# Expert stage of the GNN+MoE kernel: second expert product moved to split float32r, weight and hidden buffers and the engine hand-offs rearranged

A Trainium2 kernel in raw Bass, reviewed for correctness before it was run.

## The reference

~~~python
import numpy as np
import jax
import jax.numpy as jnp
def _softmax(x, axis=-1):
    return jax.nn.softmax(x, axis=axis)
def _gelu(x):
    return jax.nn.gelu(x, approximate=True)
def _silu(x):
    return jax.nn.silu(x)
def _sigmoid(x):
    return jax.nn.sigmoid(x)
def _layernorm(x, axis=-1, eps=1e-05):
    m = jnp.mean(x, axis=axis, keepdims=True)
    v = jnp.var(x, axis=axis, keepdims=True)
    return (x - m) / jnp.sqrt(v + eps)
def _scatter_add(tgt, idx, src, axis=0):
    return tgt.at[idx].add(src)
def _segment_sum(src, seg, n):
    return jax.ops.segment_sum(src, seg, n)
kernel_name = 'mk_gnn_ffn_d1_gnn_r8_13c8d2'
def setup_inputs(seed: int=0):
    np.random.seed(seed)
    _w = jnp.asarray
    def _rec_inputs():
        import jax
        import jax.numpy as jnp
        _gk = jax.random.key(seed)
        x = -0.0006008 + 1.001 * jax.random.normal(jax.random.fold_in(_gk, 1), (6250, 256), jnp.float32)
        src = jax.random.randint(jax.random.fold_in(_gk, 2), (100000,), 0, 6250, jnp.int32)
        dst = jnp.minimum((6250 * jax.random.uniform(jax.random.fold_in(_gk, 3), (100000,)) ** 2.0).astype(jnp.int32), 49999)
        _o = jnp.argsort(dst, stable=True)
        src = src[_o]
        dst = dst[_o]
        return (x, src, dst)
    x, src, dst = _rec_inputs()
    def _L0_gnn_setup():
        import jax, jax.numpy as jnp
        import numpy as np
        N = 1250
        E = 40000
        D = 256
        key = jax.random.key(seed)
        ks = jax.random.split(key, 10)
        s = 1.0 / np.sqrt(D)
        return {'x0': jax.random.normal(ks[0], (N, D), jnp.float32), 'edge_index': jax.random.randint(ks[1], (2, E), 0, N, jnp.int32), 'W1': jax.random.normal(ks[2], (D, D), jnp.float32) * s, 'b1': jax.random.normal(ks[3], (D,), jnp.float32) * s, 'W2': jax.random.normal(ks[4], (D, D), jnp.float32) * s, 'b2': jax.random.normal(ks[5], (D,), jnp.float32) * s, 'wa1': jax.random.normal(ks[6], (D,), jnp.float32) * s, 'ba1': jax.random.normal(ks[7], (1,), jnp.float32) * s, 'wa2': jax.random.normal(ks[8], (D,), jnp.float32) * s, 'ba2': jax.random.normal(ks[9], (1,), jnp.float32) * s}
    _L0_gnn_all = _L0_gnn_setup()
    _L0_gnn_in = {k: v for k, v in _L0_gnn_all.items() if k in ('W1', 'b1', 'W2', 'b2', 'wa1', 'ba1', 'wa2', 'ba2')}
    del _L0_gnn_all
    def _L0_ffn_setup():
        import jax, jax.numpy as jnp
        import numpy as np
        TOP_K = 2
        key = jax.random.key(seed)
        ks = jax.random.split(key, 4)
        B, L, D, H, E = (8, 512, 256, 1024, 8)
        s = 0.02
        return {'x': jax.random.normal(ks[0], (B, L, D), jnp.float32), 'Wg': jax.random.normal(ks[1], (D, E), jnp.float32) * s, 'bg': jnp.zeros((E,), jnp.float32), 'W1': jax.random.normal(ks[2], (E, D, H), jnp.float32) * s, 'b1': jnp.zeros((E, H), jnp.float32), 'W2': jax.random.normal(ks[3], (E, H, D), jnp.float32) * s, 'b2': jnp.zeros((E, D), jnp.float32)}
    _L0_ffn_all = _L0_ffn_setup()
    _L0_ffn_in = {k: v for k, v in _L0_ffn_all.items() if k in ('Wg', 'bg', 'W1', 'b1', 'W2', 'b2')}
    del _L0_ffn_all
    return {'x': x, 'src': src, 'dst': dst, 'L0_gnn_W1': _L0_gnn_in['W1'], 'L0_gnn_b1': _L0_gnn_in['b1'], 'L0_gnn_W2': _L0_gnn_in['W2'], 'L0_gnn_b2': _L0_gnn_in['b2'], 'L0_gnn_wa1': _L0_gnn_in['wa1'], 'L0_gnn_ba1': _L0_gnn_in['ba1'], 'L0_gnn_wa2': _L0_gnn_in['wa2'], 'L0_gnn_ba2': _L0_gnn_in['ba2'], 'L0_ffn_Wg': _L0_ffn_in['Wg'], 'L0_ffn_bg': _L0_ffn_in['bg'], 'L0_ffn_W1': _L0_ffn_in['W1'], 'L0_ffn_b1': _L0_ffn_in['b1'], 'L0_ffn_W2': _L0_ffn_in['W2'], 'L0_ffn_b2': _L0_ffn_in['b2']}
def reference(x, src, dst, L0_gnn_W1, L0_gnn_b1, L0_gnn_W2, L0_gnn_b2, L0_gnn_wa1, L0_gnn_ba1, L0_gnn_wa2, L0_gnn_ba2, L0_ffn_Wg, L0_ffn_bg, L0_ffn_W1, L0_ffn_b1, L0_ffn_W2, L0_ffn_b2):
    import jax
    import jax.numpy as jnp
    def _L0_gnn_ref(x0, edge_index, W1, b1, W2, b2, wa1, ba1, wa2, ba2):
        import jax, jax.numpy as jnp
        import numpy as np
        N = 1250
        E = 40000
        D = 256
        n = x0.shape[0]
        leaky = lambda v: jax.nn.leaky_relu(v, 0.2)
        x0_i = leaky(x0 @ W1 + b1)
        x0_j = leaky(x0 @ W2 + b2)
        a1 = x0_i @ wa1 + ba1[0]
        a2 = x0_j @ wa2 + ba2[0]
        row, col = (edge_index[0], edge_index[1])
        att = jax.nn.sigmoid(a1[row] + a2[col])
        msg = att[:, None] * x0_j[col]
        out = jax.ops.segment_sum(msg, row, num_segments=n)
        return out + x0
    def _L0_ffn_ref(x, Wg, bg, W1, b1, W2, b2):
        import jax, jax.numpy as jnp
        import numpy as np
        TOP_K = 2
        B, L, D = x.shape
        E = W1.shape[0]
        xf = x.reshape(-1, D)
        gate_logits = xf @ Wg + bg
        top_w, top_i = jax.lax.top_k(gate_logits, TOP_K)
        top_w = jax.nn.softmax(top_w, axis=-1)
        w_dense = jnp.sum(jax.nn.one_hot(top_i, E, dtype=xf.dtype) * top_w[..., None], axis=1)
        out = jnp.zeros_like(xf)
        for e in range(E):
            h = jax.nn.gelu(xf @ W1[e] + b1[e], approximate=False)
            out = out + w_dense[:, e:e + 1] * (h @ W2[e] + b2[e])
        return out.reshape(B, L, D)
    edge_index = jnp.stack([src, dst])
    x = x + _L0_gnn_ref(_layernorm(x, axis=-1), edge_index, L0_gnn_W1, L0_gnn_b1, L0_gnn_W2, L0_gnn_b2, L0_gnn_wa1, L0_gnn_ba1, L0_gnn_wa2, L0_gnn_ba2)
    x = x + _L0_ffn_ref(_layernorm(x, axis=-1)[None], L0_ffn_Wg, L0_ffn_bg, L0_ffn_W1, L0_ffn_b1, L0_ffn_W2, L0_ffn_b2)[0]
    return x
_drawn_inputs = setup_inputs
def setup_inputs(seed=0):
    import zlib
    import numpy as np
    out = dict(_drawn_inputs(seed))
    spreads = {'L0_ffn_bg': (0.0, 0.697), 'L0_ffn_b1': (0.0, 0.8), 'L0_ffn_b2': (0.0, 0.486)}
    factors = {'L0_gnn_b1': 6.461, 'L0_ffn_W1': 3.17, 'L0_ffn_W2': 2.947}
    for name, (base, spread) in spreads.items():
        noise = np.random.default_rng([zlib.crc32(name.encode()), seed]).standard_normal(out[name].shape)
        drawn = base * np.exp(spread * noise) if base else spread * noise
        out[name] = jnp.asarray(drawn.astype(out[name].dtype))
    for name, factor in factors.items():
        out[name] = (out[name] * factor).astype(out[name].dtype)
    return out
~~~

## The kernel before

This version passed the check below.

Parts that the change does not touch are left out, as marked.

~~~python
from contextlib import ExitStack
import concourse.bass as bass
from concourse import mybir
ALU = mybir.AluOpType
ACT = mybir.ActivationFunctionType
AX_X = mybir.AxisListType.X
F32 = mybir.dt.float32
F32R = mybir.dt.float32r
F16 = mybir.dt.float16
BF16 = mybir.dt.bfloat16
I32 = mybir.dt.int32
U16 = mybir.dt.uint16
U32 = mybir.dt.uint32
P = 128
EPS = 1e-5
SLOPE = 0.2
TOP_K = 2
TURN = 10
BACKS = 8
FFN_ROWS = 256
SLOTS = 3
RUN = 2 * SLOTS
GROUP = 8
BODY = 16
QUARTER = 4
QUARTERS = BODY // QUARTER
SLOTS_G = 8
LEAD = 4
SORTS_PER_BODY = 2
PERIOD = BODY // SORTS_PER_BODY
def ceil_div(a, b):
    return -(-a // b)
def gnn_moe_kernel(nc, x, src, dst, g_w1, g_b1, g_w2, g_b2, wa1, ba1, wa2, ba2,
                   w_gate, b_gate, f_w1, f_b1, f_w2, f_b2, out):
    N, D = x.shape
    (E,) = src.shape
    X, _, H = f_w1.shape
    KD, KH = D // P, H // P
    REAL = ceil_div(N, P)
    LAST = N - (REAL - 1) * P
    NB = ceil_div(REAL, 2) * 2
    EC = ceil_div(E, P)
    FULL = E // P
    CENTRE = 1 << 15
    TAIL = E - FULL * P
    COLS = ceil_div(EC, GROUP) * GROUP
    def tiles_for(cols):
        return (cols * P + REAL * (P - 1)) // P
    WA = 368
    WB = COLS - WA
    WB_REAL = EC - WA
    TA = ceil_div(tiles_for(WA), BODY) * BODY
    TB = ceil_div(tiles_for(WB_REAL), BODY) * BODY
    TMAX = max(TA, TB)
    SORT_BODIES = WB // GROUP // SORTS_PER_BODY
    assert WB % (GROUP * SORTS_PER_BODY) == 0 and SORT_BODIES <= TA // BODY
    assert TB % 2 == 0 and TB // 2 <= 512 and TA <= 512 and max(WA, WB) <= 512
    PARTS = ((0, WA, TA), (WA, WB, TB))
    CUTS = (((0, TA),), ((0, TB // 2), (TB // 2, TB)))
    FT = (TOP_K * N + X * (FFN_ROWS - 1)) // FFN_ROWS
    DEAD = 1 << 14
    ROW = D + 1
    table = nc.dram_tensor("table", (NB * P, ROW), F32).ap()
    xs = nc.dram_tensor("xs", (FT * FFN_ROWS, D), F32).ap()
    os = nc.dram_tensor("os", (FT * FFN_ROWS, D), F32).ap()
    with ExitStack() as ctx:
        def sb(name, shape, dt=F32):
            return ctx.enter_context(nc.sbuf_tensor(name, shape, dt))
        def sem(name):
            return ctx.enter_context(nc.semaphore(name))
        banks = [ctx.enter_context(nc.psum_tensor(f"bank{i}", [P, 512], F32)) for i in range(8)]
# ... lines 72 to 92 left out
        wk = [sb(f"wk{k}", [P, NB]) for k in range(TOP_K)]
        idx = [sb(f"idx{k}", [P, NB]) for k in range(TOP_K)]
        eh = [sb(f"eh{k}", [P, X, NB]) for k in range(TOP_K)]
        ehs = sb("ehs", [P, X, NB])
        esc = sb("esc", [P, X, NB])
        valid = sb("valid", [P, NB])
        etot = sb("etot", [P, X])
        et = sb("et", [P, 6, X])
        eti = sb("eti", [P, X], I32)
        posk_f = sb("posk_f", [P, NB])
        posk = sb("posk", [P, NB, TOP_K], I32)
        placesk = sb("placesk", [P, 4, TOP_K], I32)
        ecmp = sb("ecmp", [P, FT, X])
        esum = sb("esum", [P, FT])
        expert = sb("expert", [P, FT], I32)
        fresh = sb("fresh", [P, 2, FT], I32)
        edges = ctx.enter_context(ExitStack())
        def sbe(name, shape, dt=F32):
            return edges.enter_context(nc.sbuf_tensor(name, shape, dt))
        part = [dict(
            sender=sbe(f"sender{n}", [P, t + BODY], I32), receiver=sbe(f"receiver{n}", [P, t]),
            block=sbe(f"block{n}", [P, t], I32)) for n, (_, _, t) in enumerate(PARTS)]
        a1row = sbe("a1row", [P, NB, P])
        ring = sbe("ring", [P, BODY, ROW])
        gate = sbe("gate", [P, SLOTS_G, P])
        lhs = sbe("lhs", [P, SLOTS_G, P])
        places = sbe("places", [P, QUARTERS, QUARTER], I32)
        ringflat = ring[:, :, :].rearrange("p a b -> p (a b)")
        zeros = ringflat[:, 0:4 * D]
        yn = ringflat[:, 0:8 * D].rearrange("p (a b) -> p a b", a=8)
        ynT = gate[:, 0:4, :]
        ARENA = 18448
# ... lines 125 to 196 left out
        def flat(ap):
            return ap.rearrange("p a b -> p (a b)")
        s_dummy = sem("carries_pool_waits")
        s_dve = sem("carries_dve_waits")
        s_pe = sem("carries_pe_waits")
# ... lines 202 to 206 left out
        XG = [0, 12, 24, 36, REAL - 1]
# ... lines 208 to 239 left out
        def set_tables(pool):
            numbers = carry_i
            nc.gpsimd.iota(numbers, [[1, COLS]], base=0, channel_multiplier=0).then_inc(s_iota, 1)
            pool.wait_ge(s_iota, 1)
            nc.gpsimd.tensor_copy(row_f[:, :], numbers[:, 0:TMAX])
            nc.gpsimd.tensor_copy(iota_16[:, :], numbers[:, 0:TMAX]).then_inc(s_iota, 1)
            for n, (_, _, t) in enumerate(PARTS):
                nc.gpsimd.memset(part[n]["sender"][:, t:t + BODY], 0)
            for tile in (first_rows, below[:, :], below16, ident[:, :], valid[:, :]):
                nc.gpsimd.memset(tile, 1.0)
            nc.gpsimd.memset(sel, 1.0).then_inc(s_iota, 1)
            pool.wait_ge(s_iota, 3)
            nc.gpsimd.affine_select(out=first_rows, in_=first_rows, pattern=[[0, P]], base=REAL - 1,
# ... lines 253 to 262 left out
            nc.gpsimd.tensor_copy(iota_m, numbers[:, 0:P].unsqueeze(2).to_broadcast([P, P, GROUP]))
            nc.gpsimd.tensor_copy(iota_1[:, :], numbers[:, 1:P + 1]).then_inc(s_iota, 1)
        s_mask = sem("mask_ready")
        s_counted = sem("mask_counted")
# ... lines 267 to 291 left out
        RANK_CUTS = ((0, WA), (WA, COLS))
# ... lines 293 to 311 left out
        with nc.Block() as block:
            @block.gpsimd
            def _(pool):
                set_tables(pool)
                pool.sem_inc(s_acc, 2)
                with pool.Fori(0, NB // 2) as b_2:
                    b = b_2 * 2
                    for u in range(2):
                        pool.wait_ge(s_xn, b + (u + 1))
                        a = acc[:, bass.ds(b + u, 1), :].rearrange("p b d -> p (b d)")
                        nc.gpsimd.tensor_tensor(a, a, xn[:, u, :], ALU.add).then_inc(s_acc, 1)
            @block.vector
            def _(dve):
# ... lines 325 to 384 left out
                def take(k, slot):
# ... lines 386 to 388 left out
                    for c, (a, z) in enumerate(RANK_CUTS):
                        last = nc.vector.copy_predicated(pos_f[:, a:z], mask[slot][:, a:z].bitcast(U16),
                                                         banks[2 + 2 * slot + c][:, 0:z - a])
                    last.then_inc(s_ranked, 1)
                    dve.wait_ge(s_ranked, k + 2)
                def rows(b, u):
                    dve.wait_ge(s_fifth, b + (u + 1))
                    dve.wait_ge(s_dot, b + (u + 1))
# ... lines 397 to 399 left out
                    for side in range(2):
                        last = nc.vector.tensor_tensor_reduce(out=junk[:, u, side, :], in0=xij[:, u, side, 0:D],
                                                              in1=wa[:, side, :], scale=1.0, scalar=ba[:, side:side + 1],
                                                              op0=ALU.mult, op1=ALU.add, accum_out=xij[:, u, side, D:ROW])
                    last.then_inc(s_leaky, 1)
                    dve.wait_ge(s_leaky, b * 2 + (2 * u + 2))
                    dve.wait_ge(s_a1b, b + (u + 1))
                    nc.vector.tensor_scalar(a1diag[:, u, :], ident[:, :], xij[:, u, 1, D:ROW], None,
                                            ALU.mult).then_inc(s_xij, 1)
                def turn(b, last=False):
                    for u in range(2):
                        take(b + (u + 1), u)
# ... lines 412 to 426 left out
            def _(act):
# ... lines 428 to 433 left out
                def normalize(b, u):
                    act.wait_ge(s_acc, b + (u + 1))
                    act.wait_ge(s_xnT, b + (u + 1))
                    nc.scalar.activation(xn[:, u, :], flat(acc[:, bass.ds(b + u, 1), :]), ACT.Identity,
                                         scale=rstd[:, bass.ds(b + u, 1)], bias=shift[:, bass.ds(b + u, 1)]).then_inc(s_xn, 1)
                def copy_xt(b, u):
                    act.wait_ge(s_xnT, b + (u + 3))
# ... lines 441 to 446 left out
                def copy_a1(b, u):
                    act.wait_ge(s_a1b, b + (u + 3))
                    nc.scalar.copy(flat(a1row[:, bass.ds(b + u, 1), :]), banks[7][:, 0:P]).then_inc(s_a1r, 1)
                def turn(b, first=False, last=False):
                    for u in range(2):
                        if not last:
# ... lines 453 to 470 left out
            def _(pe):
# ... lines 472 to 478 left out
                with pe.Fori(0, NB // TURN) as i:
                    for u in range(TURN):
                        pe.wait_ge(s_mask, i * TURN + (u + 1))
                        pe.sem_inc(s_pe, 1)
                        for c, (a, z) in enumerate(RANK_CUTS):
                            mm = nc.tensor.matmul(banks[c][:, 0:z - a], unit[:, bass.ds(P - u - i * TURN, P)], mask[u % 2][:, a:z],
                                                  start=False, stop=False)
                        mm.then_inc(s_counted, 1)
                for c, (a, z) in enumerate(RANK_CUTS):
                    mm = nc.tensor.matmul(banks[c][:, 0:z - a], unit[:, 0:P], iota_16[:, 0:z - a], start=False, stop=True)
                mm.then_inc(s_cnt, 1)
                pe.wait_ge(s_tiles, 1)
                pe.wait_ge(s_iota, 4)
                nc.tensor.matmul(banks[2][:, 0:2], below[:, :], small[:, 0:2], start=True, stop=True).then_inc(s_base, 1)
                pe.wait_ge(s_carry, 1)
                for n, (c0, w, t) in enumerate(PARTS):
                    pe.wait_ge(s_cmp, n + 1)
                    for k, (a, z) in enumerate(CUTS[n]):
                        mm = nc.tensor.matmul(banks[2 + k][:, 0:z - a], first_rows, after[:, a:z], start=True, stop=True)
                    mm.then_inc(s_blk, 1)
                def ranks(b, u):
                    pe.wait_ge(s_mask, b + (NB + u + 1))
                    pe.wait_ge(s_ranked, b + (u + 1))
                    for c, (a, z) in enumerate(RANK_CUTS):
                        o = banks[2 + 2 * u + c][:, 0:z - a]
                        nc.tensor.matmul(o, below16, mask[u][:, a:z], start=True, stop=False)
                        for d in range(2):
                            mm = nc.tensor.matmul(o, flat(sel[:, bass.ds(b + u, 1), :]), carry[d][:, a:z],
                                                  start=False, stop=(d == 1))
                    mm.then_inc(s_rank, 1)
                def transposes(b, u):
                    pe.wait_ge(s_xn, b + (u + 1))
                    pe.wait_ge(s_xt, b + (u + 2))
                    for k in range(KD):
                        mm = nc.tensor.transpose(banks[6][:, u * D + k * P:u * D + (k + 1) * P],
                                                 xn[:, u, k * P:(k + 1) * P], ident[:, :])
                    mm.then_inc(s_xnT, 1)
                def linears(b, u):
                    pe.wait_ge(s_xt, b + (u + 3))
                    pe.wait_ge(s_xij, b + (u + 1))
                    for k in range(KD):
                        nc.tensor.matmul(banks[u][:, :], xt[:, u, k, :], wcat[:, k, :], start=(k == 0), stop=False)
                    nc.tensor.matmul(banks[u][:, :], ones16[0:96, :], bias3[0:96, :], start=False, stop=True).then_inc(s_lin, 1)
                def spread_a1(b, u):
                    pe.wait_ge(s_xij, b + (u + 3))
                    pe.wait_ge(s_a1r, b + (u + 1))
                    nc.tensor.matmul(banks[7][:, 0:P], ones[:, :], a1diag[:, u, :], start=True, stop=True).then_inc(s_a1b, 1)
                def turn(b, first=False, last=False):
                    for u in range(2):
                        ranks(b, u)
# ... lines 529 to 565 left out
        SORT_BANKS = ((0, 1), (2, 4))
        def one_hots(dve, n, g, slot, step=None):
            c0, w, t = PARTS[n]
            at = g + ((PARTS[0][1] // GROUP if n else 0) + 1)
# ... lines 570 to 572 left out
            for c in range(GROUP) if step is None else (step,):
                if c == 0:
                    dve.wait_ge(s_moved, at)
                    nc.vector.tensor_tensor(hot[slot], iota_m, rep(posl_16), ALU.is_equal).then_inc(s_lone, 1)
                if c == 3 and n == 1:
                    dve.wait_ge(s_lone, at)
                    nc.vector.tensor_tensor(hot1[slot], hot[slot], rep(v1_16), ALU.mult)
                if c == 5 and n == 1:
# ... lines 581 to 583 left out
                if c == GROUP - 1:
                    last.then_inc(s_hot, 1)
        def first_number(pool, g, slot):
            pool.wait_ge(s_lone, g + 1)
            nc.gpsimd.tensor_tensor(hot1[slot], hot[slot], v1_16[:, bass.ds(g * GROUP, GROUP)].unsqueeze(1)
                                    .to_broadcast([P, P, GROUP]), ALU.mult).then_inc(s_hot1, 1)
        def second_number(act, g, slot):
            act.wait_ge(s_lone, g + 1)
            for c in range(GROUP):
                last = nc.scalar.activation(hot2[slot][:, :, c], hot[slot][:, :, c], ACT.Copy,
                                            scale=v2_f[:, bass.ds(g * GROUP + c, 1)])
            last.then_inc(s_hot2, 1)
        def move(pe, n, g, slot, cs=range(GROUP)):
            done = PARTS[0][1] // GROUP if n else 0
# ... lines 598 to 607 left out
            if cs[-1] == GROUP - 1:
                mm.then_inc(s_moved, 1)
        def open_or_close(n, first):
            for v in range(2):
                for k, (a, z) in enumerate(CUTS[n]):
                    mm = nc.tensor.matmul(banks[SORT_BANKS[n][v] + k][:, 0:z - a], unit[:, 0:P], iota_16[:, 0:z - a],
                                          start=first, stop=not first)
            mm.then_inc(s_opened if first else s_sorted, 1)
        def decode(dve, link, n):
            dve.wait_ge(s_sorted, n + 1)
# ... lines 618 to 675 left out
        def stage_places(n, q, t0):
            nc.scalar.copy(places[:, q, :], part[n]["sender"][:, bass.ds(t0, QUARTER)]).then_inc(s_place, 1)
        def gates(act, regs, n, i, done):
            for q in range(QUARTERS):
# ... lines 680 to 682 left out
                for u in range(QUARTER):
                    act.wait_ge(s_lhs, t0 + (done + u + 1))
                    nc.scalar.activation(gate[:, (q * QUARTER + u) % SLOTS_G, :], flat(a1row[:, bass.ds(blocks[u], 1), :]),
                                         ACT.Sigmoid, bias=ring[:, q * QUARTER + u, D:ROW]).then_inc(s_gate, 1)
                stage_places(n, q, t0 + BODY)
        def gated(dve, n, t, j, done):
            dve.wait_ge(s_gate, t + (done + j + 1))
            dve.wait_ge(s_sum, t + (done + j + 1 + BODY - SLOTS_G))
            nc.vector.scalar_tensor_tensor(out=lhs[:, j % SLOTS_G, :], in0=iota_1[:, :],
                                           scalar=part[n]["receiver"][:, bass.ds(t + j, 1)], in1=gate[:, j % SLOTS_G, :],
                                           op0=ALU.is_equal, op1=ALU.mult).then_inc(s_lhs, 1)
        def lhs_and_add(dve, regs, n, i, done, between=None, last=False):
            t = i * BODY
            for j in range(BODY):
# ... lines 697 to 717 left out
        with nc.Block() as block:
# ... lines 719 to 730 left out
            def _(dve):
# ... lines 732 to 736 left out
                for j in range(LEAD):
                    gated(dve, 0, 0, j, 0)
                def sort_body(i, last=False):
                    def step(j):
                        group = j // PERIOD + 1
                        if not (last and group == SORTS_PER_BODY):
# ... lines 743 to 800 left out
        with nc.Block() as block:
            @block.vector
            def _(dve):
# ... lines 804 to 815 left out
                for k in range(TOP_K):
# ... lines 817 to 823 left out
                    if k == 0:
                        link(nc.vector.tensor_tensor(hit[:, :, :], rest, idx[k][:, :].unsqueeze(2).to_broadcast([P, NB, X]),
                                                     ALU.is_equal))
                        link(nc.vector.scalar_tensor_tensor(out=logits[:, :, :], in0=hit[:, :, :], scalar=-3e38,
                                                            in1=logits[:, :, :], op0=ALU.mult, op1=ALU.add))
                nc.vector.tensor_tensor(diff[:, :], top[:, 0, :], top[:, 1, :], ALU.subtract).then_inc(s_diff, 1)
                experts_f = row_f[:, 0:X].unsqueeze(2).to_broadcast([P, X, NB])
                for k in range(TOP_K):
# ... lines 832 to 847 left out
                link(nc.vector.tensor_tensor_scan(out=et[:, 1, :], data0=ones[:, 0:X], data1=et[:, 0, :], initial=0.0,
                                                  op0=ALU.mult, op1=ALU.add))
                link(nc.vector.tensor_tensor(et[:, 2, :], et[:, 1, :], et[:, 0, :], ALU.subtract))
                link(nc.vector.scalar_tensor_tensor(out=et[:, 3, :], in0=et[:, 2, :], scalar=float(FFN_ROWS),
                                                    in1=banks[6][:, 0:X], op0=ALU.mult, op1=ALU.add))
                link(nc.vector.tensor_tensor(esc[:, :, :], esc[:, :, :], et[:, 3, :].unsqueeze(2).to_broadcast([P, X, NB]),
                                             ALU.add))
                for k in range(TOP_K):
                    link(nc.vector.tensor_tensor(eh[k][:, :, :], eh[k][:, :, :], esc[:, :, :], ALU.mult))
                    link(nc.vector.tensor_reduce(posk_f[:, :], eh[k][:, :, :].rearrange("p e b -> p b e"), AX_X, ALU.add))
                    link(nc.vector.tensor_copy(posk[:, :, k], posk_f[:, :]))
                link(nc.vector.tensor_tensor(ecmp[:, :, 0:X - 1], row_f[:, 0:FT].unsqueeze(2).to_broadcast([P, FT, X - 1]),
                                             et[:, 1, 0:X - 1].unsqueeze(1).to_broadcast([P, FT, X - 1]), ALU.is_ge))
                link(nc.vector.tensor_reduce(esum[:, :], ecmp[:, :, 0:X - 1], AX_X, ALU.add))
                link(nc.vector.tensor_copy(expert[:, :], esum[:, :]))
                for n, before in enumerate((2, SLOTS)):
                    nc.vector.memset(fresh[:, n, 0:before], 1)
                    link(nc.vector.tensor_tensor(fresh[:, n, before:FT], esum[:, before:FT], esum[:, 0:FT - before],
                                                 ALU.not_equal))
            @block.scalar
            def _(act):
                act.sem_inc(s_ynTc, 2)
                act.wait_ge(s_b1, 1)
                nc.scalar.copy(b1T[:, :], banks[5][:, 0:X * KH]).then_inc(s_b1c, 1)
                act.wait_ge(s_var, 2)
                nc.scalar.activation(rstd[:, :], rstd[:, :], ACT.Sqrt).then_inc(s_sd, 1)
                with act.Fori(0, NB // 2) as b_2:
                    b = b_2 * 2
                    for u in range(2):
                        act.wait_ge(s_ynT, b + (u + 3))
                        nc.scalar.copy(ynT[:, u * KD:(u + 1) * KD, :],
                                       banks[u][:, 0:KD * P].rearrange("p (k m) -> p k m", k=KD)).then_inc(s_ynTc, 1)
                act.wait_ge(s_diff, 1)
                nc.scalar.activation(wk[0][:, :], diff[:, :], ACT.Sigmoid)
                nc.scalar.activation(wk[1][:, :], diff[:, :], ACT.Sigmoid, scale=-1.0).then_inc(s_wk, 1)
            @block.tensor
            def _(pe):
                pe.sem_inc(s_ynT, 2)
                nc.tensor.transpose(banks[5][:, 0:X * KH], b1raw[:, :], ident[0:X * KH, 0:X * KH]).then_inc(s_b1, 1)
                def transposes(b, u):
                    pe.wait_ge(s_yn, b + (u + 1))
                    pe.wait_ge(s_ynTc, b + (u + 1))
                    for k in range(KD):
                        mm = nc.tensor.transpose(banks[u][:, k * P:(k + 1) * P], yn[:, u, k * P:(k + 1) * P], ident[:, :])
                    mm.then_inc(s_ynT, 1)
                def products(b, u):
                    pe.wait_ge(s_ynTc, b + (u + 3))
                    for k in range(KD):
                        mm = nc.tensor.matmul(banks[7][:, bass.ds((b + u) * X, X)], ynT[:, u * KD + k, :], wg[:, k, :],
                                              start=(k == 0), stop=(k == KD - 1))
                    mm.then_inc(s_logit, 1)
                for u in range(2):
                    transposes(0, u)
# ... lines 901 to 907 left out
                nc.tensor.matmul(banks[6][:, 0:X], below[:, :], etot[:, :], start=True, stop=True)
                nc.tensor.matmul(banks[6][:, X:2 * X], ones[:, :], etot[:, :], start=True, stop=True).then_inc(s_eoff, 1)
        s_tok = sem("token_rows_ready")
        s_sent = [sem(f"rows_sent{u}") for u in range(4)]
        s_sfree = sem("token_rows_free")
        with nc.Block() as block:
# ... lines 914 to 927 left out
            def _(pool):
                def send(u, rows):
                    for k in range(TOP_K):
                        pool.indirect_dma_start(out=xs[:, :],
                                                out_offset=bass.IndirectOffsetOnAxis(ap=placesk[0:rows, u, k:k + 1], axis=0),
                                                in_=yn[0:rows, u, :], in_offset=None).then_inc(s_sent[u], 16)
                with pool.Fori(0, (REAL - 1) // 4) as b_4:
                    b = b_4 * 4
# ... lines 936 to 941 left out
            @block.sync
            def _(sp):
                sp.sem_inc(s_sfree, 4)
                with sp.Fori(0, (REAL - 1) // 4) as b_4:
                    b = b_4 * 4
                    for u in range(4):
                        sp.wait_ge(s_sent[u], 8 * b + 16 * TOP_K)
                        sp.sem_inc(s_sfree, 1)
                sp.wait_ge(s_sent[0], (REAL - 1) // 4 * 16 * TOP_K + 16 * TOP_K)
        edges.close()
        experts = ctx.enter_context(ExitStack())
        def buffers(name, shape, dt=F32, count=2):
            tiles = [experts.enter_context(nc.sbuf_tensor(f"{name}{n}", [P] + shape, dt)) for n in range(count)]
            return [t[:, :, :] for t in tiles]
        W1 = buffers("W1_", [KD, H])
        W2 = buffers("W2_", [KH, D], count=SLOTS)
        b2all = buffers("b2all", [X, D], count=1)[0]
        hT = buffers("hT", [KH, FFN_ROWS])
        xg = buffers("xg", [2, D])
        yo = buffers("yo", [2, D])
        xgh = buffers("xgh", [KD, FFN_ROWS], F32R)
        xgl = buffers("xgl", [KD, FFN_ROWS], F32R)
        W1h, W1l = buffers("W1part", [KD, H], F32R)
        s_wl1 = [sem(f"first_weights_loaded{w}") for w in range(2)]
        s_wl2 = [sem(f"second_weights_loaded{w}") for w in range(SLOTS)]
        s_xg = [sem(f"expert_rows_loaded{u}") for u in range(2)]
        s_b2 = sem("b2_loaded")
        s_xT = sem("rows_transposed")
        s_xTc = sem("rows_T_ready")
        s_xh = sem("rows_hi_ready")
        s_w1h = sem("first_weights_hi_ready")
        s_w1l = sem("first_weights_lo_ready")
        s_mm1 = sem("hidden_ready")
        s_gelu = sem("gelu_ready")
        HB = 4
        s_mm2 = sem("expert_out_ready")
        s_yo = sem("expert_rows_ready")
        s_st = [sem(f"expert_rows_stored{u}") for u in range(2)]
        s_yofree = sem("expert_rows_free")
        def each_tile(eng, step, first=0):
            count = (FT - first) // RUN
            with eng.Fori(0, count) as i:
                for j in range(RUN):
                    step(i * RUN, j + first)
            for j in range(count * RUN + first, FT):
                step(count * RUN, j - count * RUN)
        def at(t, j):
            return bass.ds(t + j, 1) if not isinstance(t, int) else slice(t + j, t + j + 1)
        with nc.Block() as block:
            @block.sync
            def _(sp):
                sp.dma_start(flat(b2all), f_b2.rearrange("e d -> (e d)").partition_broadcast(P)).then_inc(s_b2, 16)
                def load(t, j):
                    rows, w = j % 2, j % SLOTS
                    row0 = (t + j) * FFN_ROWS
                    e = sp.value_load(expert[0:1, at(t, j)], min_val=0, max_val=X - 1)
                    new1 = sp.value_load(fresh[0:1, 0, at(t, j)], min_val=0, max_val=1)
                    new2 = sp.value_load(fresh[0:1, 1, at(t, j)], min_val=0, max_val=1)
                    sp.wait_ge(s_xT, t + (j + 1))
                    rows_of = xs[bass.ds(row0, FFN_ROWS), :] if not isinstance(row0, int) else xs[row0:row0 + FFN_ROWS, :]
                    sp.dma_start(xg[rows], rows_of.rearrange("(s p) d -> p s d", p=P)).then_inc(s_xg[rows], 16)
                    sp.wait_ge(s_w1l, t + (j + 1))
                    sp.dma_start(W1[rows], f_w1[bass.ds(e, 1)].rearrange("a (k p) h -> p (a k) h", p=P), cond=new1
                                 ).then_inc(s_wl1[rows], 16)
                    sp.wait_ge(s_mm2, t + (j + 1))
                    sp.dma_start(W2[w], f_w2[bass.ds(e, 1)].rearrange("a (k p) d -> p (a k) d", p=P), cond=new2
                                 ).then_inc(s_wl2[w], 16)
                each_tile(sp, load)
            @block.tensor
            def _(pe):
                pe.sem_inc(s_mm2, SLOTS)
                pe.sem_inc(s_xT, 2)
                def turn_rows(t, j):
                    u = j % 2
                    pe.wait_ge(s_xg[u], t * 8 + 16 * (j // 2 + 1))
                    pe.wait_ge(s_xTc, t + (j + 1))
                    for k in range(KD):
                        for s in range(2):
                            mm = nc.tensor.transpose(banks[0][:, k * FFN_ROWS + s * P:k * FFN_ROWS + (s + 1) * P],
                                                     xg[u][:, s, k * P:(k + 1) * P], ident[:, :])
                    mm.then_inc(s_xT, 1)
                def up(t, j):
                    u = j % 2
                    pe.wait_ge(s_w1l, t + (j + 3))
                    pe.wait_ge(s_xTc, t + (j + 2))
                    for h in range(KH):
                        pe.wait_ge(s_gelu, t * KH + (KH * j + h + 1))
                        products = [(w_, x_, k) for k in range(KD) for w_, x_ in ((W1h, xgh), (W1h, xgl), (W1l, xgh))]
                        for n, (w_, x_, k) in enumerate(products):
                            mm = nc.tensor.matmul(banks[1 + h % HB][:, 0:FFN_ROWS], w_[:, k, h * P:(h + 1) * P],
                                                  x_[u][:, k, :], start=(n == 0), stop=(n == len(products) - 1))
                        mm.then_inc(s_mm1, 1)
                def down(t, j):
                    u, w = j % 2, j % SLOTS
                    pe.wait_ge(s_wl2[w], t // SLOTS * 16 + 16 * (j // SLOTS + 1))
                    pe.wait_ge(s_yo, t + (j + 1))
                    pe.wait_ge(s_gelu, t * KH + (KH * (j + 1) + HB))
                    for s in range(2):
                        for h in range(KH):
                            mm = nc.tensor.matmul(banks[5 + u][:, s * D:(s + 1) * D], hT[u][:, h, s * P:(s + 1) * P],
                                                  W2[w][:, h, :], start=(h == 0), stop=(h == KH - 1))
                    mm.then_inc(s_mm2, 1)
                def step(t, j):
                    up(t, j)
                    if not (isinstance(t, int) and t + j + 1 == FT):
                        turn_rows(t, j + 1)
                    down(t, j - 1)
                turn_rows(0, 0)
                turn_rows(0, 1)
                up(0, 0)
                each_tile(pe, step, 1)
                down(FT - 1 - (FT - 1) % RUN, (FT - 1) % RUN)
            @block.scalar
            def _(act):
                act.sem_inc(s_gelu, HB)
                def gelus(t, j):
                    e = act.value_load(expert[0:1, at(t, j)], min_val=0, max_val=X - 1)
                    act.wait_ge(s_mm2, t + (j + 2))
                    for h in range(KH):
                        act.wait_ge(s_mm1, t * KH + (KH * j + h + 1))
                        nc.scalar.activation(hT[j % 2][:, h, :], banks[1 + h % HB][:, 0:FFN_ROWS],
                                             ACT.Gelu, bias=b1T[:, bass.ds(e * KH + h, 1)]).then_inc(s_gelu, 1)
                def first_weights(t, j):
                    act.wait_ge(s_wl1[j % 2], t * 8 + 16 * (j // 2 + 1))
                    nc.scalar.copy(W1h, W1[j % 2]).then_inc(s_w1h, 1)
                def step(t, j):
                    gelus(t, j)
                    if not (isinstance(t, int) and t + j + 1 == FT):
                        first_weights(t, j + 1)
                first_weights(0, 0)
                each_tile(act, step)
            @block.vector
            def _(dve):
                dve.sem_inc(s_yo, 2)
                dve.wait_ge(s_b2, 16)
                def turn(t, j):
                    dve.wait_ge(s_xT, t + (j + 3))
                    nc.vector.tensor_copy(flat(xgh[j % 2]), banks[0][:, :]).then_inc(s_xh, 1)
                    dve.wait_ge(s_xh, t + (j + 1))
                    nc.vector.tensor_tensor(flat(xgl[j % 2]), banks[0][:, :], flat(xgh[j % 2]).bitcast(F32), ALU.subtract
                                            ).then_inc(s_xTc, 1)
                def first_weights(t, j):
                    dve.wait_ge(s_w1h, t + (j + 1))
                    nc.vector.tensor_tensor(W1l, W1[j % 2], W1h.bitcast(F32), ALU.subtract).then_inc(s_w1l, 1)
                def finish(t, j):
                    e = dve.value_load(expert[0:1, at(t, j)], min_val=0, max_val=X - 1)
                    dve.wait_ge(s_mm2, t + (j + 1 + SLOTS))
                    dve.wait_ge(s_yofree, t + (j + 1))
                    nc.vector.tensor_tensor(yo[j % 2], banks[5 + j % 2][:, :].rearrange("p (s d) -> p s d", s=2),
                                            b2all[:, bass.ds(e, 1), :].to_broadcast([P, 2, D]), ALU.add).then_inc(s_yo, 1)
                def step(t, j):
                    if not (isinstance(t, int) and t + j + 1 == FT):
                        turn(t, j + 1)
                        first_weights(t, j + 1)
                    finish(t, j - 1)
                dve.sem_inc(s_xTc, 1)
                dve.sem_inc(s_w1l, 2)
                turn(0, 0)
                turn(0, 1)
                first_weights(0, 0)
                first_weights(0, 1)
                each_tile(dve, step, 1)
                finish(FT - 1 - (FT - 1) % RUN, (FT - 1) % RUN)
            @block.gpsimd
            def _(pool):
                pool.sem_inc(s_yofree, 2)
                with pool.Fori(0, FT // 2) as t_2:
                    t = t_2 * 2
                    for u in range(2):
                        pool.wait_ge(s_yo, t + (u + 3))
                        pool.sem_inc(s_dummy, 1)
                        pool.dma_start(os[bass.ds((t + u) * FFN_ROWS, FFN_ROWS), :].rearrange("(s p) d -> p s d", p=P),
                                       yo[u]).then_inc(s_st[u], 16)
                    for u in range(2):
                        pool.wait_ge(s_st[u], t * 8 + 16)
                        pool.sem_inc(s_yofree, 1)
        s_stage = sem("places_back_staged")
        s_back = [sem(f"rows_back{u}") for u in range(BACKS)]
        s_mix = sem("token_mixed")
        s_res = sem("results_ready")
        s_out = [sem(f"out_stored{u}") for u in range(BACKS)]
        s_ofree = sem("result_buffers_free")
        experts.close()
        back = sb("back", [P, BACKS, 2, D])
        placesb = sb("placesb", [P, BACKS, TOP_K], I32)
        AHEAD = BACKS // 2
        WHOLE = REAL - 1
        assert WHOLE % BACKS == 0
        with nc.Block() as block:
            @block.gpsimd
            def _(pool):
                def fetch(b, u, rows=P):
                    pool.wait_ge(s_stage, b + (u + 1))
                    pool.sem_inc(s_dummy, 1)
# ... lines 1136 to 1144 left out
            def _(dve):
                def stage(b, u):
                    dve.wait_ge(s_ofree, b + (u + 1))
                    nc.vector.tensor_copy(placesb[:, u % BACKS, :], flat(posk[:, bass.ds(b + u, 1), :])).then_inc(s_stage, 1)
                def mix(b, u, rows=P):
                    dve.wait_ge(s_back[u], b * (16 * TOP_K // BACKS) + 16 * TOP_K)
                    block = bass.ds(b + u, 1)
# ... lines 1152 to 1170 left out
            def _(sp):
                sp.sem_inc(s_ofree, BACKS)
                def store(b, u, rows=P):
                    sp.wait_ge(s_res, b + (u + 1))
                    to = out[bass.ds((b + u) * P, P), :] if rows == P else out[WHOLE * P:N, :]
                    sp.dma_start(to, back[0:rows, u, 1, :]).then_inc(s_out[u], 16)
                def release(b, u):
                    sp.wait_ge(s_out[u], b * (16 // BACKS) + 16)
                    sp.sem_inc(s_ofree, 1)
# ... lines 1180 to 1189 left out
_INS = ["x", "src", "dst", "L0_gnn_W1", "L0_gnn_b1", "L0_gnn_W2", "L0_gnn_b2", "L0_gnn_wa1", "L0_gnn_ba1",
        "L0_gnn_wa2", "L0_gnn_ba2", "L0_ffn_Wg", "L0_ffn_bg", "L0_ffn_W1", "L0_ffn_b1", "L0_ffn_W2", "L0_ffn_b2"]
def kernel(**inputs):
# ... lines 1193 to 1198 left out
    for name in _INS:
        a = _np.ascontiguousarray(inputs[name])
        arrays[f"in_{name}_dram"] = a
        args.append(nc.dram_tensor(f"in_{name}_dram", a.shape, _mybir.dt.from_np(a.dtype), kind="ExternalInput").ap())
    shape = inputs["x"].shape
    out = nc.dram_tensor("out_dram", shape, _mybir.dt.float32, kind="ExternalOutput").ap()
# ... lines 1205 to 1208 left out
~~~

## The change

The second expert matmul now uses the three-product float32r split that the first already used: high×high, high×low and low×high. The Scalar engine writes each GELU result twice, once in fp32 into `hidden` and once rounded into `hh`, and GpSimd subtracts the two into `hl`. The Vector engine splits W2 into `W2h`/`W2l` and also takes over the high part of W1. Raw W2 drops from three buffers to two, so one `fresh` flag row serves both weight loads, and GpSimd's output stores are interleaved with its new subtractions.

~~~diff
--- before.py
+++ after.py
@@ -17,10 +17,9 @@
 TOP_K = 2
 TURN = 10
 BACKS = 8
 FFN_ROWS = 256
-SLOTS = 3
-RUN = 2 * SLOTS
+RUN = 6
 GROUP = 8
 BODY = 16
 QUARTER = 4
 QUARTERS = BODY // QUARTER
@@ -104,9 +103,9 @@
         placesk = sb("placesk", [P, 4, TOP_K], I32)
         ecmp = sb("ecmp", [P, FT, X])
         esum = sb("esum", [P, FT])
         expert = sb("expert", [P, FT], I32)
-        fresh = sb("fresh", [P, 2, FT], I32)
+        fresh = sb("fresh", [P, FT], I32)
         edges = ctx.enter_context(ExitStack())
         def sbe(name, shape, dt=F32):
             return edges.enter_context(nc.sbuf_tensor(name, shape, dt))
         part = [dict(
@@ -859,12 +858,10 @@
                 link(nc.vector.tensor_tensor(ecmp[:, :, 0:X - 1], row_f[:, 0:FT].unsqueeze(2).to_broadcast([P, FT, X - 1]),
                                              et[:, 1, 0:X - 1].unsqueeze(1).to_broadcast([P, FT, X - 1]), ALU.is_ge))
                 link(nc.vector.tensor_reduce(esum[:, :], ecmp[:, :, 0:X - 1], AX_X, ALU.add))
                 link(nc.vector.tensor_copy(expert[:, :], esum[:, :]))
-                for n, before in enumerate((2, SLOTS)):
-                    nc.vector.memset(fresh[:, n, 0:before], 1)
-                    link(nc.vector.tensor_tensor(fresh[:, n, before:FT], esum[:, before:FT], esum[:, 0:FT - before],
-                                                 ALU.not_equal))
+                nc.vector.memset(fresh[:, 0:2], 1)
+                link(nc.vector.tensor_tensor(fresh[:, 2:FT], esum[:, 2:FT], esum[:, 0:FT - 2], ALU.not_equal))
             @block.scalar
             def _(act):
                 act.sem_inc(s_ynTc, 2)
                 act.wait_ge(s_b1, 1)
@@ -953,24 +950,30 @@
         def buffers(name, shape, dt=F32, count=2):
             tiles = [experts.enter_context(nc.sbuf_tensor(f"{name}{n}", [P] + shape, dt)) for n in range(count)]
             return [t[:, :, :] for t in tiles]
         W1 = buffers("W1_", [KD, H])
-        W2 = buffers("W2_", [KH, D], count=SLOTS)
+        W2 = buffers("W2_", [KH, D])
         b2all = buffers("b2all", [X, D], count=1)[0]
-        hT = buffers("hT", [KH, FFN_ROWS])
+        hidden = buffers("hidden", [KH, FFN_ROWS], count=1)[0]
         xg = buffers("xg", [2, D])
         yo = buffers("yo", [2, D])
         xgh = buffers("xgh", [KD, FFN_ROWS], F32R)
         xgl = buffers("xgl", [KD, FFN_ROWS], F32R)
         W1h, W1l = buffers("W1part", [KD, H], F32R)
+        W2h, W2l = buffers("W2part", [KH, D], F32R)
+        hh = buffers("hidden_hi", [KH, FFN_ROWS], F32R)
+        hl = buffers("hidden_lo", [KH, FFN_ROWS], F32R)
         s_wl1 = [sem(f"first_weights_loaded{w}") for w in range(2)]
-        s_wl2 = [sem(f"second_weights_loaded{w}") for w in range(SLOTS)]
+        s_wl2 = [sem(f"second_weights_loaded{w}") for w in range(2)]
         s_xg = [sem(f"expert_rows_loaded{u}") for u in range(2)]
         s_b2 = sem("b2_loaded")
         s_xT = sem("rows_transposed")
         s_xTc = sem("rows_T_ready")
         s_xh = sem("rows_hi_ready")
         s_w1h = sem("first_weights_hi_ready")
+        s_w2h = sem("second_weights_hi_ready")
+        s_w2l = sem("second_weights_lo_ready")
+        s_hl = sem("hidden_lo_ready")
         s_w1l = sem("first_weights_lo_ready")
         s_mm1 = sem("hidden_ready")
         s_gelu = sem("gelu_ready")
         HB = 4
@@ -991,26 +994,25 @@
             @block.sync
             def _(sp):
                 sp.dma_start(flat(b2all), f_b2.rearrange("e d -> (e d)").partition_broadcast(P)).then_inc(s_b2, 16)
                 def load(t, j):
-                    rows, w = j % 2, j % SLOTS
+                    u = j % 2
                     row0 = (t + j) * FFN_ROWS
                     e = sp.value_load(expert[0:1, at(t, j)], min_val=0, max_val=X - 1)
-                    new1 = sp.value_load(fresh[0:1, 0, at(t, j)], min_val=0, max_val=1)
-                    new2 = sp.value_load(fresh[0:1, 1, at(t, j)], min_val=0, max_val=1)
+                    new = sp.value_load(fresh[0:1, at(t, j)], min_val=0, max_val=1)
                     sp.wait_ge(s_xT, t + (j + 1))
                     rows_of = xs[bass.ds(row0, FFN_ROWS), :] if not isinstance(row0, int) else xs[row0:row0 + FFN_ROWS, :]
-                    sp.dma_start(xg[rows], rows_of.rearrange("(s p) d -> p s d", p=P)).then_inc(s_xg[rows], 16)
+                    sp.dma_start(xg[u], rows_of.rearrange("(s p) d -> p s d", p=P)).then_inc(s_xg[u], 16)
                     sp.wait_ge(s_w1l, t + (j + 1))
-                    sp.dma_start(W1[rows], f_w1[bass.ds(e, 1)].rearrange("a (k p) h -> p (a k) h", p=P), cond=new1
-                                 ).then_inc(s_wl1[rows], 16)
-                    sp.wait_ge(s_mm2, t + (j + 1))
-                    sp.dma_start(W2[w], f_w2[bass.ds(e, 1)].rearrange("a (k p) d -> p (a k) d", p=P), cond=new2
-                                 ).then_inc(s_wl2[w], 16)
+                    sp.dma_start(W1[u], f_w1[bass.ds(e, 1)].rearrange("a (k p) h -> p (a k) h", p=P), cond=new
+                                 ).then_inc(s_wl1[u], 16)
+                    sp.wait_ge(s_w2l, t + (j + 1))
+                    sp.dma_start(W2[u], f_w2[bass.ds(e, 1)].rearrange("a (k p) d -> p (a k) d", p=P), cond=new
+                                 ).then_inc(s_wl2[u], 16)
                 each_tile(sp, load)
             @block.tensor
             def _(pe):
-                pe.sem_inc(s_mm2, SLOTS)
+                pe.sem_inc(s_mm2, 2)
                 pe.sem_inc(s_xT, 2)
                 def turn_rows(t, j):
                     u = j % 2
                     pe.wait_ge(s_xg[u], t * 8 + 16 * (j // 2 + 1))
@@ -1031,16 +1033,17 @@
                             mm = nc.tensor.matmul(banks[1 + h % HB][:, 0:FFN_ROWS], w_[:, k, h * P:(h + 1) * P],
                                                   x_[u][:, k, :], start=(n == 0), stop=(n == len(products) - 1))
                         mm.then_inc(s_mm1, 1)
                 def down(t, j):
-                    u, w = j % 2, j % SLOTS
-                    pe.wait_ge(s_wl2[w], t // SLOTS * 16 + 16 * (j // SLOTS + 1))
+                    u = j % 2
                     pe.wait_ge(s_yo, t + (j + 1))
-                    pe.wait_ge(s_gelu, t * KH + (KH * (j + 1) + HB))
+                    pe.wait_ge(s_w2l, t + (j + 3))
+                    pe.wait_ge(s_hl, t * KH + KH * (j + 2))
                     for s in range(2):
-                        for h in range(KH):
-                            mm = nc.tensor.matmul(banks[5 + u][:, s * D:(s + 1) * D], hT[u][:, h, s * P:(s + 1) * P],
-                                                  W2[w][:, h, :], start=(h == 0), stop=(h == KH - 1))
+                        products = [(h_, w_, h) for h in range(KH) for h_, w_ in ((hh, W2h), (hh, W2l), (hl, W2h))]
+                        for n, (h_, w_, h) in enumerate(products):
+                            mm = nc.tensor.matmul(banks[5 + u][:, s * D:(s + 1) * D], h_[u][:, h, s * P:(s + 1) * P],
+                                                  w_[:, h, :], start=(n == 0), stop=(n == len(products) - 1))
                     mm.then_inc(s_mm2, 1)
                 def step(t, j):
                     up(t, j)
                     if not (isinstance(t, int) and t + j + 1 == FT):
@@ -1055,22 +1058,17 @@
             def _(act):
                 act.sem_inc(s_gelu, HB)
                 def gelus(t, j):
                     e = act.value_load(expert[0:1, at(t, j)], min_val=0, max_val=X - 1)
-                    act.wait_ge(s_mm2, t + (j + 2))
+                    act.wait_ge(s_mm2, t + (j + 1))
                     for h in range(KH):
                         act.wait_ge(s_mm1, t * KH + (KH * j + h + 1))
-                        nc.scalar.activation(hT[j % 2][:, h, :], banks[1 + h % HB][:, 0:FFN_ROWS],
-                                             ACT.Gelu, bias=b1T[:, bass.ds(e * KH + h, 1)]).then_inc(s_gelu, 1)
-                def first_weights(t, j):
-                    act.wait_ge(s_wl1[j % 2], t * 8 + 16 * (j // 2 + 1))
-                    nc.scalar.copy(W1h, W1[j % 2]).then_inc(s_w1h, 1)
-                def step(t, j):
-                    gelus(t, j)
-                    if not (isinstance(t, int) and t + j + 1 == FT):
-                        first_weights(t, j + 1)
-                first_weights(0, 0)
-                each_tile(act, step)
+                        act.wait_ge(s_hl, t * KH + (KH * j + h + 1))
+                        for to in (hidden, hh[j % 2]):
+                            last = nc.scalar.activation(to[:, h, :], banks[1 + h % HB][:, 0:FFN_ROWS],
+                                                        ACT.Gelu, bias=b1T[:, bass.ds(e * KH + h, 1)])
+                        last.then_inc(s_gelu, 1)
+                each_tile(act, gelus)
             @block.vector
             def _(dve):
                 dve.sem_inc(s_yo, 2)
                 dve.wait_ge(s_b2, 16)
@@ -1079,43 +1077,78 @@
                     nc.vector.tensor_copy(flat(xgh[j % 2]), banks[0][:, :]).then_inc(s_xh, 1)
                     dve.wait_ge(s_xh, t + (j + 1))
                     nc.vector.tensor_tensor(flat(xgl[j % 2]), banks[0][:, :], flat(xgh[j % 2]).bitcast(F32), ALU.subtract
                                             ).then_inc(s_xTc, 1)
-                def first_weights(t, j):
+                def first_hi(t, j):
+                    dve.wait_ge(s_wl1[j % 2], t * 8 + 16 * (j // 2 + 1))
+                    if not (isinstance(t, int) and t + j == 0):
+                        dve.wait_ge(s_mm1, t * KH + KH * j)
+                    nc.vector.tensor_copy(W1h, W1[j % 2]).then_inc(s_w1h, 1)
+                def first_lo(t, j):
                     dve.wait_ge(s_w1h, t + (j + 1))
                     nc.vector.tensor_tensor(W1l, W1[j % 2], W1h.bitcast(F32), ALU.subtract).then_inc(s_w1l, 1)
+                def second_weights(t, j):
+                    dve.wait_ge(s_wl2[j % 2], t * 8 + 16 * (j // 2 + 1))
+                    dve.wait_ge(s_mm2, t + (j + 2))
+                    nc.vector.tensor_copy(W2h, W2[j % 2]).then_inc(s_w2h, 1)
+                    dve.wait_ge(s_w2h, t + (j + 1))
+                    nc.vector.tensor_tensor(W2l, W2[j % 2], W2h.bitcast(F32), ALU.subtract).then_inc(s_w2l, 1)
                 def finish(t, j):
                     e = dve.value_load(expert[0:1, at(t, j)], min_val=0, max_val=X - 1)
-                    dve.wait_ge(s_mm2, t + (j + 1 + SLOTS))
+                    dve.wait_ge(s_mm2, t + (j + 3))
                     dve.wait_ge(s_yofree, t + (j + 1))
                     nc.vector.tensor_tensor(yo[j % 2], banks[5 + j % 2][:, :].rearrange("p (s d) -> p s d", s=2),
                                             b2all[:, bass.ds(e, 1), :].to_broadcast([P, 2, D]), ALU.add).then_inc(s_yo, 1)
                 def step(t, j):
                     if not (isinstance(t, int) and t + j + 1 == FT):
+                        first_hi(t, j + 1)
                         turn(t, j + 1)
-                        first_weights(t, j + 1)
+                        first_lo(t, j + 1)
                     finish(t, j - 1)
+                    second_weights(t, j)
                 dve.sem_inc(s_xTc, 1)
                 dve.sem_inc(s_w1l, 2)
+                dve.sem_inc(s_w2l, 2)
+                first_hi(0, 0)
                 turn(0, 0)
                 turn(0, 1)
-                first_weights(0, 0)
-                first_weights(0, 1)
+                first_lo(0, 0)
+                second_weights(0, 0)
+                first_hi(0, 1)
+                first_lo(0, 1)
                 each_tile(dve, step, 1)
                 finish(FT - 1 - (FT - 1) % RUN, (FT - 1) % RUN)
             @block.gpsimd
             def _(pool):
                 pool.sem_inc(s_yofree, 2)
-                with pool.Fori(0, FT // 2) as t_2:
-                    t = t_2 * 2
-                    for u in range(2):
-                        pool.wait_ge(s_yo, t + (u + 3))
-                        pool.sem_inc(s_dummy, 1)
-                        pool.dma_start(os[bass.ds((t + u) * FFN_ROWS, FFN_ROWS), :].rearrange("(s p) d -> p s d", p=P),
-                                       yo[u]).then_inc(s_st[u], 16)
-                    for u in range(2):
-                        pool.wait_ge(s_st[u], t * 8 + 16)
-                        pool.sem_inc(s_yofree, 1)
+                pool.sem_inc(s_hl, KH)
+                def hidden_lo(t, j):
+                    for h in range(KH):
+                        pool.wait_ge(s_gelu, t * KH + (KH * j + HB + h + 1))
+                        nc.gpsimd.tensor_tensor(hl[j % 2][:, h, :], hidden[:, h, :], hh[j % 2][:, h, :].bitcast(F32),
+                                                ALU.subtract).then_inc(s_hl, 1)
+                def store(t, j):
+                    u = j % 2
+                    row0 = (t + j) * FFN_ROWS
+                    pool.wait_ge(s_yo, t + (j + 3))
+                    pool.sem_inc(s_dummy, 1)
+                    rows_of = os[bass.ds(row0, FFN_ROWS), :] if not isinstance(row0, int) else os[row0:row0 + FFN_ROWS, :]
+                    pool.dma_start(rows_of.rearrange("(s p) d -> p s d", p=P), yo[u]).then_inc(s_st[u], 16)
+                def release(t, j):
+                    pool.wait_ge(s_st[j % 2], t * 8 + 16 * (j // 2 + 1))
+                    pool.sem_inc(s_yofree, 1)
+                def step(t, j):
+                    hidden_lo(t, j)
+                    if not (isinstance(t, int) and t + j == 1):
+                        release(t, j - 2)
+                    store(t, j - 1)
+                hidden_lo(0, 0)
+                step(0, 1)
+                each_tile(pool, step, 2)
+                last = FT - 1
+                release(last - last % RUN, last % RUN - 1)
+                store(last - last % RUN, last % RUN)
+                release(last - last % RUN, last % RUN)
         s_stage = sem("places_back_staged")
         s_back = [sem(f"rows_back{u}") for u in range(BACKS)]
         s_mix = sem("token_mixed")
         s_res = sem("results_ready")
~~~

## The check

The check is the build for the chip, then a run in the instruction-level simulator with its race detector on. The run must end, and the outputs must be finite and agree with the reference within bounds. The ways it can end:

A. it passes
B. a data race: two accesses to the same memory (SBUF, PSUM or DRAM) that nothing orders, a PSUM bank conflict among them
C. a semaphore race: a wait that different increments can meet, or an increment or clear that is not ordered with a wait and can change what the wait sees
D. deadlock or hang: instructions wait on each other for ever, whether the build finds the cycle, the simulator stops, or the run times out
E. NaN or inf turns up in an output or on the way
F. wrong values: finite, but they differ from the reference by more than the check allows
G. a read of memory that was never written or still holds another tile's data, or an access out of bounds
H. the build refuses the kernel: no space, an operand or instruction that the hardware rules do not allow, or a check of the builder such as low-precision accumulation
I. the chip stops the program with an error

## The review, before the run

Sizes: FT = 14540 // 256 = 56 tiles, KH = 8, RUN = 6. Let T = t + j. `each_tile` from 0 covers 54 tiles in the loop and 2 after it. From 1 it covers 1..54 and then 55. From 2 (GpSimd) it covers 2..55 with no remainder.

**W1h/W1l (one buffer).** The high copy moved from Scalar to Vector, so it no longer follows the GELUs in program order. `dve.wait_ge(s_mm1, t * KH + KH * j)` replaces that: 8T means `up` of tiles 0..T-1 is done. `first_lo` follows on the same engine. Raw W1 is reloaded at `s_w1l` ≥ T+1, which with preset 2 means the low part of T-2 is finished. Safe.

**W2h/W2l (one buffer).** The write waits for `s_mm2` ≥ T+2. With preset 2, `down` of T-1 is complete. `down(T)` waits for `s_w2l` ≥ T+3, the low part of T. The raw W2 reload waits for `s_w2l` ≥ T+1, the low part of T-2. `s_wl2` expects 16(T//2+1); t is even, so t*8 is exact. Safe.

**hidden (one buffer).** Scalar waits for `s_hl` ≥ 8T+h+1. With preset 8, that is GpSimd's read of (T-1, h). Safe.

**hh/hl (two buffers).** Scalar waits for `s_mm2` ≥ T+1, so `down(T-2)` is done. GpSimd's write of `hl` inherits this through `s_gelu` ≥ 8T+4+h+1. `down(T)` waits for `s_hl` ≥ 8(T+2), preset 8 plus all of tiles 0..T. That also covers `hh`, because GpSimd waited on Scalar first.

**PSUM.** Both GELU reads of bank 1+h%4 precede the one `last.then_inc(s_gelu, 1)`. `up` waits until the group four back is done. Banks 5 and 6 are guarded by `s_yo` ≥ T+1. `finish` now waits for `s_mm2` ≥ T+3, correct for preset 2. The two column groups per bank run in sequence, so the second start clears bits only, as the Trainium skill's PSUM page describes.

**Stores.** `store(T)` waits for `s_yo` ≥ T+3, and `release(T)` waits for 16(T//2+1). At the end, tiles 54 and 55 both need 448 = 28×16, which is the actual count. `finish(T)` needs `s_yofree` ≥ T+1, the release of T-2, made in GpSimd's step T.

**Deadlock.** All presets precede the first blocking wait that depends on them.
- Start: `first_hi(0,1)` needs all of `up(0)`. That needs only `first_lo(0,0)`, `turn(0,0)` and GELUs running on preset `s_hl`.
- Steady state: GpSimd blocks in `store(T-1)` until `finish(T-1)`. That needs `down(T-1)`, after `up(T)` and `turn_rows(T+1)`. `up(T)` needs GELUs that, besides their own products from `up`, wait on nothing later than `hidden_lo(T-1)` and `down(T-2)`, both earlier. Loads for T+1 need second weights of T-1 and first weights of T-1, also earlier.
- Tail: `finish(54)`, `second_weights(55)` and `finish(55)` match `down(54)` and `down(55)`. No cycle.

**Fresh flags.** Both weights have two buffers, so comparing with tile T-2 fits both. The first two entries are set to 1.

**Space.** Expert buffers grow from 96 to 128 KiB per partition. The closed edge buffers that can be counted hold 60,992 bytes, plus `ARENA`. If its 18,448 are fp32 words, the default of `sbe`, the edge stage used 134,784 bytes, more than the new 131,072. The allocation is hidden, so this is inferred.

**Operands and numerics.** Matmul shapes match those in `up` (128 stationary columns, 256 moving). Scalar and Vector already wrote float32r. GpSimd writing a float32r output is new; Vector used the same `tensor_tensor` subtract with float32r output for `W1l`. Inputs are read as fp32 through `bitcast(F32)`. The low part is the residual of the same GELU, so the split is consistent.

Least trust: `hl` written as float32r by GpSimd, then the SBUF total.

A 82%, B 3%, C 1%, D 2%, E 0.5%, F 3%, G 1%, H 7%, I 0.5%.

Forecast: A.

## The result

The version passed the check.

## Why

The check passed, so the build accepted the operands and the memory, the run ended, the race detector reported nothing and the outputs stayed within bounds. No earlier try or run with a part left out is shown. What follows is traced from the code, and every slip described is not run. T means `t + j`, with FT = 56 and KH = 8.

**W1h and W1l, one copy each.** The high copy moved from Scalar to Vector and lost its place behind the GELUs in program order. `dve.wait_ge(s_mm1, t * KH + KH * j)` restores the order: `s_mm1` has no preset, so 8T means every product of `up(T-1)` is done. `first_lo` follows on the same engine. In `step`, `first_hi` comes before `turn`, so no earlier wait in that step would have covered it. Without the line, Vector could overwrite W1h while `up(T-1)` still read it.

**W2h and W2l, one copy each.** `dve.wait_ge(s_mm2, t + (j + 2))` with preset 2 means `down(T-1)` is done. In `step` the preceding `finish(t, j - 1)` waits for the same count, so the order is held twice. `down(T)` waits for `s_w2l` at T+3, which is preset 2 plus the splits of tiles 0 to T.

**hidden, one copy.** Scalar's `act.wait_ge(s_hl, t * KH + (KH * j + h + 1))`, with preset 8, waits for GpSimd's read of the same slice of tile T-1. Without it, the next tile's GELU could overwrite a slice still to be subtracted.

**hh and hl, two copies each.** `act.wait_ge(s_mm2, t + (j + 1))` means `down(T-2)` is done. GpSimd inherits that through `s_gelu`. `pe.wait_ge(s_hl, t * KH + KH * (j + 2))` counts preset 8 plus all slices of tiles 0 to T. With `j + 1` there, `down(T)` could read `hl` before it was written.

**Renumbered presets.** `s_mm2` now starts at 2, and `finish` waits for T+3, which is `down(T)`. Had the old offset of `1 + SLOTS`, that is T+4, stayed, the wait would have needed `down(T+1)`. In Vector's step for tile T+1, `finish(T)` stands before `second_weights(T+1)`. `down(T+1)` needs that split, so Vector would wait on work behind itself and the run would hang.

**GpSimd order.** In step T, `hidden_lo(T)` comes before `release(T-2)` and `store(T-1)`. The store waits for `finish(T-1)`, and in every step but the last Vector reaches that after `first_hi(T+1)`, which needs `up(T)`. The GELUs that free the banks for `up(T)` need no GpSimd work later than `hidden_lo(T-1)`, from the step before. This chain goes back to earlier work.

**Store counts.** `each_tile(pool, step, 2)` covers tiles 2 to 55 with no remainder. The two last releases wait for 54*8 + 16 = 448, which is 28 stores of 16 on each semaphore.

**Numbers.** Three of the four partial products are kept, and `hl` and `W2l` are residuals of the very values rounded into `hh` and `W2h`. The pass shows that the loss is within bounds, not how near the bounds it lies.

**Space and dtypes.** Expert buffers grow from 96 to 128 KiB per partition, and GpSimd now writes float32r. The build settles both. How much SBUF is left is not shown.

## On a chip

The pass does not show speed: the Trainium skill's SBUF page says a Vector operation with two SBUF inputs contends with a GpSimd operation that reads SBUF, and no wait in the code keeps Vector's weight splits and GpSimd's `hidden_lo` from overlapping in time. Whether a chip rounds the float32r outputs of Scalar, Vector and GpSimd as the simulator does, and how near the bounds its results would lie, rests on nothing shown.

## The review in hindsight

The forecast was right. What decided it was treating each new or renumbered wait as preset plus completed tiles or slices: `s_mm2` with preset 2, `s_hl` with preset 8, `s_w2l` with preset 2. The review then asked which tile or slice each count proved finished.

The strongest single step was seeing that the W1 high copy, once on Vector, "no longer follows the GELUs in program order", and finding the `s_mm1` wait that replaces that order. The deadlock trace also did its work, since it followed GpSimd's new mix of subtractions and stores through Vector, TensorE and Scalar and back to earlier tiles.

The two places it trusted least, the float32r output on GpSimd and the SBUF total, could not be closed from the visible code. It said so for the space and gave the build 7%, and the build accepted both. One thing it did not remark is that the `s_mm2` wait in `second_weights` repeats the one already met in `finish`. That changes nothing in the outcome.

## What to carry to other kernels

When work moves to another engine, list the orderings that program order used to give and find the wait that replaces each one, as `s_mm1` does here for the W1 high copy.
When a buffer count changes, recompute every wait on the semaphore whose preset encoded that count, as preset plus finished tiles, and check the first and last tiles by number.
When an engine gets a second job between its old ones, trace its blocking waits round all the engines and confirm that each leads to earlier work.
